# A change to a kernel

A Trainium2 kernel in raw Bass. Each change is traced through the code before it is run; then its result is given, and at the end why.

## The inputs

The reference program's inputs, by name, type and shape:

~~~text
x: float32 [64, 128, 128]
adj: float32 [64, 128, 128]
L0_gnn_widths: float32 [20]
L0_gnn_offsets: float32 [20]
L0_gnn_w_in2f: float32 [128, 128]
L0_gnn_fw1: float32 [20, 128]
L0_gnn_fb1: float32 [128]
L0_gnn_fw2: float32 [128, 128]
L0_gnn_fb2: float32 [128]
L0_gnn_ow1: float32 [128, 128]
L0_gnn_ob1: float32 [128]
L0_gnn_ow2: float32 [128, 128]
L0_gnn_ob2: float32 [128]
L1_gnn_W: float32 [128, 128]
L1_gnn_b: float32 [128]
~~~

## The kernel

This version passes the check below. Parts that the changes do not touch are left out, as marked.

~~~python
import math
from contextlib import ExitStack
import concourse.bass as bass
from concourse import mybir
F32 = mybir.dt.float32
BF16 = mybir.dt.bfloat16
U32 = mybir.dt.uint32
I32 = mybir.dt.int32
ALU = mybir.AluOpType
ACT = mybir.ActivationFunctionType
AX = mybir.AxisListType
B, N, C, R = 64, 128, 128, 20
PAIRS = B // 2
G = 2
TAB = 34
MAIN = 5
SLOTS = G * (MAIN + 1)
GROUPS, PER = SLOTS // 4, 4
RING = 3
UNROLL = 2 * RING
FIRST = 2 * C + 4 + R
PACKED = FIRST + 4 * C
CUTOFF = 5.0
LN2 = math.log(2.0)
CLAMP = 40.0
EPS = 1e-5
MAGIC = 1.5 * 2.0 ** 23
COS = [(-1.0) ** k * (math.pi / 10) ** (2 * k) / math.factorial(2 * k) for k in range(7)]
GRAPH_OF = [0, 0, 0, 0, 0, 0, 1, 1, 1, 1, 1, 1]
def build(nc, x, xT, adj, adjT, weights, biases, out):
    ctx = ExitStack()
    with ctx:
        def sb(name, shape, dt=F32):
            return ctx.enter_context(nc.sbuf_tensor(name, shape, dt))
        def pb(name, shape):
            return ctx.enter_context(nc.psum_tensor(name, shape, F32))
        def sem(name):
            return ctx.enter_context(nc.semaphore(name))
        iota_i = sb("iota_i", [N, N], I32)
        part_i = sb("part_i", [N, 1], I32)
        iota = sb("iota", [N, N])
        part = sb("part", [N, 1])
        part5 = sb("part5", [N, 1])
# ... lines 44 to 67 left out
        ADJ = sb("ADJ", [N, UNROLL, G * N])
        XT = sb("XT", [C, RING, G * N])
        KEY = sb("KEY", [N, G, N])
        KEY2 = sb("KEY2", [N, G, N])
        IDX = sb("IDX", [N, G, 16], U32)
        over = sb("over", [N, G, 16 - MAIN])
        cnt = sb("cnt", [N, RING, G], BF16)
        end = sb("end", [N, G])
        SEL = sb("SEL", [N, G, N])
        SELa = sb("SELa", [N, G, N])
        rel = sb("rel", [N, G])
        mask = sb("mask", [N, G, 16])
        picked = sb("picked", [N, G, 2, 16])
        SV = sb("SV", [N, RING, 2, SLOTS])
        RC = sb("RC", [N, RING, SLOTS])
        VB = sb("VB", [N, SLOTS, 32])
        usq = sb("usq", [N, SLOTS])
        acc = sb("acc", [N, SLOTS])
        live = sb("live", [N, SLOTS])
        YT = sb("YT", [N, RING, 2 * G, C + TAB])
        M0 = sb("M0", [N, RING, G * N])
        YW0 = sb("YW0", [N, RING, G, C])
        SQ = sb("SQ", [N, GROUPS * N])
        FT = sb("FT", [N, RING, GROUPS * N])
        negs = sb("negs", [N, G * N])
        news = sb("news", [N, 8])
        flags = sb("flags", [N, 8])
        E = sb("E", [C, PER, GROUPS * N])
        S = sb("S", [C, RING, PER, GROUPS * N])
        P = sb("P", [N, GROUPS, PER * C])
        OH = sb("OH", [N, SLOTS, N])
        AGG = sb("AGG", [C, G * N])
        X = sb("X", [N, RING, G * C])
        XB = sb("XB", [N, RING, G * C])
        HM = sb("HM", [C, G * N])
        L2 = sb("L2", [C, G * N])
        S2 = sb("S2", [C, G * N])
        Z = sb("Z", [N, G * C])
# ... lines 106 to 111 left out
        ADN = sb("ADN", [N, RING, G * N])
# ... lines 113 to 116 left out
        U = sb("U", [N, G * C])
        V = sb("V", [N, G * C])
        Z2 = sb("Z2", [N, G * C])
        OUT = sb("OUT", [N, RING, G * C])
# ... lines 121 to 130 left out
        H = pb("H", [N, PER, 512])
        Wb = [pb(f"Wb{k}", [N, PER * C]) for k in range(2)]
        AG = pb("AG", [N, 512])
        M = pb("M", [N, 512])
        HH = H[:, :, 0:GROUPS * N]
        T1, T2, T3, T4 = (H[:, k, 0:G * N].rearrange("p (g c) -> p g c", g=G) for k in range(4))
        RANK = M[:, 504:506]
        GO = M[:, 0:G * (C + TAB)].rearrange("p (g c) -> p g c", g=G)
        def pair(t):
            return t.rearrange("p (g c) -> p g c", g=G)
# ... lines 141 to 166 left out
        scat_mm = [sem(f"scat_mm{g}") for g in range(GROUPS)]
# ... lines 168 to 179 left out
        def wait(eng, which, value):
            if not isinstance(value, int) or value > 0:
                eng.wait_ge(which, value)
        block = ctx.enter_context(nc.Block())
        LAG = {"A": 0, "B1": 1, "B2": 2, "C1": 3, "N1": 4, "C2": 4, "N2": 5}
        AHEAD = 2
        def steps(eng, step, lag=LAG["N2"]):
            first = lag + 1
            rolls = (PAIRS - first) // UNROLL
            for t in range(first):
                step(t, t // UNROLL, t % UNROLL)
            with eng.Fori(0, rolls) as q:
                for k in range(UNROLL):
                    c = first + k
                    step(q * UNROLL + c, q + c // UNROLL, c % UNROLL)
            for t in range(first + UNROLL * rolls, PAIRS + lag):
                step(t, t // UNROLL, t % UNROLL)
        def on(t, stage):
            return not isinstance(t, int) or 0 <= t - LAG[stage] < PAIRS
        def w_bank(r, g):
            return (GROUPS * r + g) % 2
        def slot(r, lag=0):
            return (r - lag) % RING
        def turn(cyc, r, lag, ring=RING):
            return cyc * (UNROLL // ring) + (r - lag) // ring, (r - lag) % ring
        def load_a(sp, n, r):
            wait(sp, s["y_mm"], n - 2)
            sp.dma_start(XT[:, slot(r), :], xT[n]).then_inc(loadA[r], 16)
            wait(sp, s["key_ready"], n - 5)
            wait(sp, s["m0_ready"], n - 5)
            wait(sp, s["neg_ready"], n - 5)
            wait(sp, s["a2_mm"], n - 5)
            sp.dma_start(ADJ[:, r, :], adjT[n]).then_inc(loadA[r], 16)
        def load_x(sp, n, r):
            wait(sp, s["xb_ready"], n - 2)
            sp.dma_start(X[:, r, :], x[n]).then_inc(loadX[r], 16)
        def load_d(sp, n, r):
            wait(sp, s["ns_ready"], n - 2)
            sp.dma_start(ADN[:, r, :], adj[n]).then_inc(loadD[r], 16)
        @block.sync
        def _(sp):
            sp.dma_start(ADJ[:, 0, :], adjT[0]).then_inc(loadA[0], 16)
            sp.dma_start(XT[:, 0, :], xT[0]).then_inc(loadA[0], 16)
            sp.dma_start(packed[:, 0:FIRST], weights[:, 0:FIRST]).then_inc(w_dma, 16)
            sp.dma_start(packed[:, FIRST:PACKED], weights[:, FIRST:PACKED]).then_inc(c_dma, 16)
            sp.dma_start(rows[:], biases.partition_broadcast(N)).then_inc(c_dma, 16)
            def step(t, cyc, r):
                def has(lag):
                    return not isinstance(t, int) or 0 <= t - lag < PAIRS
                if has(0) and not (isinstance(t, int) and t == 0):
                    load_a(sp, t, r)
                if has(LAG["B2"]):
                    load_x(sp, t - LAG["B2"], slot(r, LAG["B2"]))
                if has(LAG["C2"]):
                    load_d(sp, t - LAG["C2"], slot(r, LAG["C2"]))
                lag = LAG["N2"] + AHEAD
                if has(lag):
                    rr = turn(cyc, r, lag)[1]
                    wait(sp, s["out_ready"], t - lag + 1)
                    sp.dma_start(out[t - lag], OUT[:, rr, :]).then_inc(stored[rr], 16)
            steps(sp, step, LAG["N2"] + AHEAD)
            for r in range(RING):
                sp.wait_ge(stored[r], 16 * ((PAIRS - r + RING - 1) // RING))
            sp.wait_ge(flag_ready, 1)
            general = sp.value_load(flag_i[0:1, 0:1], min_val=0, max_val=1)
            with sp.If(general > 0):
                with sp.Fori(0, PAIRS) as n:
                    sp.dma_start(ADJ[:, 0, :], adjT[n]).then_inc(g_load, 16)
                    sp.dma_start(ADN[:, 0, :], adj[n]).then_inc(g_load, 16)
                    sp.dma_start(XT[:, 0, :], xT[n]).then_inc(g_load, 16)
# ... lines 250 to 255 left out
        POOL_HOT = range(7, 12)
        def one_hot(eng, q, idx, w):
            return eng.tensor_scalar(OH[:, q, :], iota[:], idx, w, ALU.is_equal, ALU.mult)
        @block.gpsimd
        def _(pool):
# ... lines 261 to 263 left out
            def step(t, cyc, r):
                if on(t, "B2"):
                    wait(pool, scat_mm[1], t - 2)
                    wait(pool, scat_mm[2], t - 2)
                    c, rr = turn(cyc, r, 2)
                    wait(pool, loadX[rr], c * 16 + 16)
                    wait(pool, s["z_ready"], t - 4)
                    nc.gpsimd.tensor_tensor(pair(XB[:, rr, :]), pair(X[:, rr, :]),
                                            ob2_bc.unsqueeze(1).broadcast_to([N, G, C]), ALU.add).then_inc(s["xb_ready"], 1)
                    for q in POOL_HOT:
                        last = one_hot(nc.gpsimd, q, SV[:, rr, 1, q:q + 1], RC[:, rr, q:q + 1])
                        if q % PER == PER - 1:
                            last.then_inc(oh_pool[q // PER], 1)
                if on(t, "C2"):
                    rr = slot(r, 4)
                    wait(pool, s["v_ready"], t - 3)
                    wait(pool, s["out_ready"], t - 4)
                    nc.gpsimd.tensor_tensor(Z2[:], V[:], X1[:, rr, :], ALU.add).then_inc(s["z2_ready"], 1)
                if on(t, "A"):
                    wait(pool, s["slots_ready"], t + 1)
                    val = SV[:, slot(r), 0, :]
                    nc.gpsimd.tensor_tensor(usq[:], val, val, ALU.mult)
                    nc.gpsimd.tensor_scalar(live[:], val, 0.0, None, ALU.is_gt)
                    nc.gpsimd.drain()
                    nc.gpsimd.tensor_scalar(acc[:], usq[:], COS[6], COS[5], ALU.mult, ALU.add)
                    for k in range(4, -1, -1):
                        nc.gpsimd.drain()
                        nc.gpsimd.tensor_tensor(acc[:], acc[:], usq[:], ALU.mult)
                        nc.gpsimd.drain()
                        nc.gpsimd.tensor_scalar(acc[:], acc[:], 1.0, COS[k], ALU.mult, ALU.add)
                    nc.gpsimd.drain()
                    nc.gpsimd.tensor_tensor(acc[:], acc[:], acc[:], ALU.mult)
                    nc.gpsimd.drain()
                    nc.gpsimd.tensor_tensor(RC[:, slot(r), :], acc[:], live[:], ALU.mult).then_inc(s["rc_ready"], 1)
                    if isinstance(t, int) and t == 0:
                        pool.wait_ge(v_setup, 1)
                    wait(pool, s["agg_mm"], t - 2)
                    wait(pool, s["y_ready"], t + 1)
                    nc.gpsimd.tensor_tensor(YW0[:, slot(r), :, :], YT[:, slot(r), 0:2 * G:2, 0:C],
                                            W0_bc[:].unsqueeze(1).broadcast_to([N, G, C]), ALU.mult).then_inc(s["yw0_ready"], 1)
                    nc.gpsimd.drain()
            steps(pool, step)
        def act_rstd(act, q, value, k0, k1):
            act.wait_ge(q["mv_ready"], value)
            nc.scalar.activation(lnv[:, k0:k1, :], mv[:, k0:k1, :, 1], ACT.Ln, bias=EPSC)
            nc.scalar.drain()
            nc.scalar.activation(rstd[:, k0:k1, :], lnv[:, k0:k1, :], ACT.Exp, scale=-0.5).then_inc(q["rs_ready"], 1)
        def act_norm(act, q, value, k, src, dst, done):
            act.wait_ge(q["shift_ready"], value)
            for g in range(G):
                last = nc.scalar.activation(dst[:, g * C:(g + 1) * C], src[:, g * C:(g + 1) * C], ACT.Identity,
                                            bias=shift[:, k, g:g + 1], scale=rstd[:, k, g:g + 1])
            last.then_inc(done, 1)
        def act_rowsum(act, q, n, rr):
            wait(act, q["rn_ready"], n)
            for g in range(G):
                last = nc.scalar.activation(scrap[:, g * N:(g + 1) * N], ADN[:, rr, g * N:(g + 1) * N], ACT.Identity, accum_out=ns[:, g:g + 1])
            last.then_inc(q["ns_ready"], 1)
        def act_a2(act, q, n):
            act.wait_ge(q["a2_mm"], n + 1)
            nc.scalar.copy(pair(A2[:]), T3).then_inc(q["a2_ready"], 1)
        @block.scalar
        def _(act):
            nc.scalar.preload_act_table_set("natural_log_exp_and_others")
            act.wait_ge(v_c0, 1)
            def w0_gauss():
                act.wait_ge(v_c1, 1)
                nc.scalar.activation(f0[:, 0:1], noff_c, ACT.Square)
                nc.scalar.drain()
                nc.scalar.activation(f0[:, 1:2], f0[:, 0:1], ACT.Exp, scale=coef_c).then_inc(a_c1, 1)
            def w0_soft():
                act.wait_ge(v_c2, 1)
                nc.scalar.activation(s0[:, 1:2], s0[:, 0:1], ACT.Exp)
                nc.scalar.drain()
                nc.scalar.activation(s0[:, 2:3], s0[:, 1:2], ACT.Ln, bias=0.5, scale=0.5).then_inc(a_c2, 1)
            def soft(t):
                act.wait_ge(s["ow1_mm"], t - 2)
                nc.scalar.activation(pair(L2[:]), T1, ACT.Exp, bias=OB1, accum_out=news[:, 5:6]).then_inc(s["e2_ready"], 1)
                wait(act, s["ow2_mm"], t - 3)
                act.wait_ge(s["e2_ready"], t - 2)
                nc.scalar.activation(S2[:], L2[:], ACT.Ln, bias=0.5, scale=0.5).then_inc(s["s2_ready"], 1)
            def repeat_values(t, r):
                act.wait_ge(s["slots_ready"], t + 1)
                wait(act, s["bcast_mm"], t)
                nc.scalar.copy(VB[:], SV[:, slot(r), 0, :].unsqueeze(2).broadcast_to([N, SLOTS, 32])).then_inc(s["vb_ready"], 1)
            def overflow_rows(t, r):
                act.wait_ge(s["gather_mm"], t + 1)
                nc.scalar.copy(YT[:, slot(r), 1:2 * G:2, :], GO).then_inc(s["yo_ready"], 1)
            def step(t, cyc, r):
                n1, n2 = on(t, "N1"), on(t, "N2")
                early = isinstance(t, int) and t < 2
                late = isinstance(t, int) and t > PAIRS + 1
                if on(t, "C1"):
                    act.wait_ge(s["agg_mm"], t - 2)
                    wait(act, s["ow1_mm"], t - 3)
                    nc.scalar.copy(AGG[:], AG[:, 0:G * N]).then_inc(s["agg_ready"], 1)
                if on(t, "A") or on(t, "C1"):
                    wait(act, s["flags_ready"], t)
                if on(t, "C1") and late:
                    soft(t)
                if on(t, "A"):
                    c, ra = turn(cyc, r, 0, UNROLL)
                    act.wait_ge(loadA[ra], c * 32 + 32)
                    nc.scalar.activation(negs[:], ADJ[:, ra, :], ACT.Relu, scale=-1.0,
                                         accum_out=news[:, 0:1]).then_inc(s["neg_ready"], 1)
                if on(t, "C2"):
                    c, rr = turn(cyc, r, 4)
                    act.wait_ge(loadD[rr], c * 16 + 16)
                    act_rowsum(act, s, t - 4, rr)
                if on(t, "A"):
                    act.wait_ge(s["y_mm"], t + 1)
                    wait(act, p_ready[2], t - 2)
                    nc.scalar.copy(YT[:, slot(r), 0:2 * G:2, 0:C], pair(M[:, 0:G * C])).then_inc(s["y_ready"], 1)
                if isinstance(t, int) and t == 0:
                    w0_gauss()
                    w0_soft()
                    overflow_rows(t, r)
                if n1 or n2:
                    act_rstd(act, s, t - 3, 0 if n1 else 1, 2 if n2 else 1)
                if on(t, "B1"):
                    act.wait_ge(s["h_mm"], t)
                    nc.scalar.activation(E[:, 0:2, :], HH[:, 0:2, :], ACT.Exp, bias=FB1)
                    if early:
                        overflow_rows(t, r)
                        repeat_values(t, r)
                    act.wait_ge(s["hb_mm"], t)
                    nc.scalar.activation(E[:, 2:PER, :], HH[:, 2:PER, :], ACT.Exp, bias=FB1).then_inc(s["e_ready"], 1)
                if n1:
                    act_norm(act, s, t - 3, 0, Z, X1[:, slot(r, 4), :], s["x1_ready"])
                if n2:
                    c, rr = turn(cyc, r, 5)
                    if not isinstance(t, int) or t - 5 >= RING:
                        act.wait_ge(stored[rr], c * 16)
                    act_norm(act, s, t - 3, 1, Z2, OUT[:, rr, :], s["out_ready"])
                if on(t, "C1") and not late:
                    soft(t)
                if on(t, "C2"):
                    act_a2(act, s, t - 4)
                if on(t, "A") and not early:
                    overflow_rows(t, r)
                if on(t, "B1"):
                    act.wait_ge(s["e_ready"], t)
                    nc.scalar.activation(S[:, slot(r, 1), :, :], E[:], ACT.Ln, bias=0.5, scale=0.5).then_inc(s["s_ready"], 1)
                if on(t, "A"):
                    if not (isinstance(t, int) and t == 1):
                        repeat_values(t, r)
                    act.wait_ge(s["bcast_mm"], t + 1)
                    nc.scalar.activation(SQ[:], M[:, 0:GROUPS * N], ACT.Square, bias=noff_c).then_inc(s["sq_ready"], 1)
                    nc.scalar.drain()
                    nc.scalar.activation(FT[:, slot(r), :], SQ[:], ACT.Exp, scale=coef_c).then_inc(s["f_ready"], 1)
            steps(act, step)
            act.wait_ge(flag_ready, 1)
            general = act.value_load(flag_i[0:1, 0:1], min_val=0, max_val=1)
            with act.If(general > 0):
                with act.Fori(0, PAIRS) as n:
                    act.wait_ge(g_load, n * 64 + 64)
                    for g in range(G):
# ... lines 421 to 442 left out
                act.nop()
        def v_residual(v, q, n, rr):
            v.wait_ge(q["ow2_mm"], n + 1)
            v.wait_ge(q["xb_ready"], n + 1)
            nc.vector.tensor_tensor(pair(Z[:]), T2, pair(XB[:, rr, :]), ALU.add).then_inc(q["z_ready"], 1)
        def v_stats(src, k):
            for g in range(G):
                last = nc.vector.bn_stats(st[:, k, g, :], src[:, g * C:(g + 1) * C])
            return last
        def v_moments(k):
            for g in range(G):
                last = nc.vector.bn_aggr(mv[:, k, g, :], st[:, k, g, :])
            return last
        def v_shift(v, q, value, k0, k1):
            v.wait_ge(q["rs_ready"], value)
            nc.vector.scalar_tensor_tensor(shift[:, k0:k1, :], mv[:, k0:k1, :, 0], -1.0, rstd[:, k0:k1, :],
                                           ALU.mult, ALU.mult).then_inc(q["shift_ready"], 1)
        def v_rn(v, q, n):
            v.wait_ge(q["ns_ready"], n + 1)
            nc.vector.reciprocal(rn[:], ns[:]).then_inc(q["rn_ready"], 1)
        def v_scale(v, q, n):
            v.wait_ge(q["rn_ready"], n + 1)
            v.wait_ge(q["out_mm"], n + 1)
            for g in range(G):
                last = nc.vector.scalar_tensor_tensor(U[:, g * C:(g + 1) * C], T4[:, g, :], rn[:, g:g + 1], bL_bc,
                                                      ALU.mult, ALU.add)
            last.then_inc(q["u_ready"], 1)
        def v_leaky(v, q, n):
            v.wait_ge(q["u_ready"], n + 1)
            nc.vector.scalar_tensor_tensor(V[:], U[:], 0.01, U[:], ALU.mult, ALU.max).then_inc(q["v_ready"], 1)
        @block.vector
        def _(v):
# ... lines 475 to 487 left out
            nc.vector.drain().then_inc(v_c0, 1)
            def columns():
                v.wait_ge(w_dma, 16)
                nc.vector.tensor_scalar(noff_c, noff_c, -1.0, None, ALU.mult)
                nc.vector.tensor_tensor(coef_c, width_c, width_c, ALU.mult)
                nc.vector.tensor_scalar(FB1L, FB1, LN2, None, ALU.subtract)
                nc.vector.tensor_scalar(OB1L, OB1, LN2, None, ALU.subtract)
                nc.vector.drain()
                nc.vector.reciprocal(coef_c, coef_c)
                nc.vector.drain()
                nc.vector.tensor_scalar(coef_c, coef_c, -0.5, None, ALU.mult).then_inc(v_c1, 1)
            def w0_hidden():
                v.wait_ge(pe_c1, 1)
                nc.vector.tensor_scalar(s0[:, 0:1], AG[:, 0:1], FB1, CLAMP, ALU.add, ALU.min).then_inc(v_c2, 1)
            def w0_columns():
                v.wait_ge(a_c2, 1)
                nc.vector.scalar_tensor_tensor(s0[:, 3:4], AG[:, 0:1], FB1L, s0[:, 2:3], ALU.add, ALU.max)
                nc.vector.drain()
                nc.vector.tensor_scalar(S2[:, 0:N], ones[:], s0[:, 3:4], None, ALU.mult).then_inc(v_c2, 1)
            def w0_rows():
                v.wait_ge(c_dma, 32)
                v.wait_ge(pe_c2, 1)
                nc.vector.tensor_tensor(W0_bc[:], AG[:, 0:C], b2_bc, ALU.add)
                nc.vector.drain().then_inc(v_setup, 1)
# ... lines 512 to 532 left out
            def times_y(t, r, rr, g):
                v.wait_ge(w_mm[g], t - 1)
                wait(v, scat_mm[g], t - 2)
                y = YT[:, rr, :, 0:C]
                if g != 1:
                    y = YT[:, rr, g, 0:C].unsqueeze(1).broadcast_to([N, PER, C])
                nc.vector.tensor_tensor(P[:, g, :].rearrange("p (t c) -> p t c", t=PER),
                                        Wb[w_bank(r, g)][:].rearrange("p (t c) -> p t c", t=PER), y, ALU.mult).then_inc(p_ready[g], 1)
            def hot(rr, q):
                last = one_hot(nc.vector, q, SV[:, rr, 1, q:q + 1], RC[:, rr, q:q + 1])
                if q % PER == PER - 1 or q + 1 in POOL_HOT:
                    last.then_inc(oh_ready[q // PER], 1)
            def step(t, cyc, r):
                a, b2, c1, n1, c2, n2 = (on(t, k) for k in ("A", "B2", "C1", "N1", "C2", "N2"))
                late = isinstance(t, int) and t > PAIRS + 1
                ra, rb = slot(r), slot(r, 2)
                tab = YT[:, ra, 0:2 * G:2, C:C + TAB]
                ovt = YT[:, ra, 1:2 * G:2, C:C + TAB]
                c, rd = turn(cyc, r, 0, UNROLL)
                if a:
                    v.wait_ge(loadA[rd], c * 32 + 32)
                    nc.vector.scalar_tensor_tensor(KEY[:], pair(ADJ[:, rd, :]), CUTOFF, pair(ADJ[:, rd, :]),
                                                   ALU.is_lt, ALU.mult).then_inc(s["key_ready"], 1)
                if n1:
                    v.wait_ge(s["z_ready"], t - 3)
                    last = v_stats(Z, 0)
                if n2:
                    v.wait_ge(s["z2_ready"], t - 4)
                    last = v_stats(Z2, 1)
                if n1 or n2:
                    last.then_inc(s["st_ready"], 1)
                if a:
                    v.wait_ge(s["key_ready"], t + 1)
                    wait(v, s["agg_mm"], t - 2)
                    nc.vector.tensor_scalar(M0[:, ra, :], ADJ[:, rd, :], 0.0, None, ALU.is_equal).then_inc(s["m0_ready"], 1)
                    for g in range(G):
                        last = nc.vector.max(tab[:, g, 0:8], KEY[:, g, :])
                    last.then_inc(s["top8_ready"], 1)
                if isinstance(t, int) and t == 0:
                    columns()
                if b2:
                    v.wait_ge(s["rc_ready"], t - 1)
                    wait(v, scat_mm[0], t - 2)
                    hot(rb, 0)
                    if a:
                        v.wait_ge(s["top8_ready"], t + 1)
                    if n1 or n2:
                        v.wait_ge(s["st_ready"], t - 3)
                    hot(rb, 1)
                elif a or n1 or n2:
                    nc.vector.drain()
                if a:
                    for g in range(G):
                        last = nc.vector.match_replace(KEY2[:, g, :], tab[:, g, 0:8], KEY[:, g, :], -1.0)
                    last.then_inc(s["key2_ready"], 1)
                    for g in range(G):
                        nc.vector.max_index(IDX[:, g, 0:8], tab[:, g, 0:8], KEY[:, g, :])
                if isinstance(t, int) and t == 0:
                    w0_hidden()
                if n1:
                    last = v_moments(0)
                if n2:
                    last = v_moments(1)
                if n1 or n2:
                    last.then_inc(s["mv_ready"], 1)
                if b2:
                    if a:
                        v.wait_ge(s["key2_ready"], t + 1)
                    hot(rb, 2)
                elif a:
                    nc.vector.drain()
                if a:
                    for g in range(G):
                        last = nc.vector.max(tab[:, g, 8:16], KEY2[:, g, :])
                    last.then_inc(s["top16_ready"], 1)
                if b2:
                    hot(rb, 3)
                    times_y(t, r, rb, 0)
                if a:
                    v.wait_ge(s["top16_ready"], t + 1)
                    nc.vector.tensor_scalar(over[:], tab[:, :, MAIN:16], 0.0, None, ALU.is_gt).then_inc(s["over_ready"], 1)
                if n1 or n2:
                    v_shift(v, s, t - 3, 0 if n1 else 1, 2 if n2 else 1)
                if c1 and late:
                    wait(v, s["x1_ready"], t - 3)
                    v_residual(v, s, t - 3, slot(r, 3))
                if a:
                    v.wait_ge(s["over_ready"], t + 1)
                    with nc.allow_low_precision(reason="whole numbers up to 11"):
                        nc.vector.tensor_reduce(cnt[:, ra, :], over[:], AX.X, ALU.add).then_inc(s["cnt_ready"], 1)
                if isinstance(t, int) and t == 1:
                    w0_rows()
                if a:
                    for g in range(G):
                        last = nc.vector.max_index(IDX[:, g, 8:16], tab[:, g, 8:16], KEY2[:, g, :])
                    last.then_inc(s["idx_ready"], 1)
                    nc.vector.tensor_copy(news[:, 1:3], tab[:, :, 15])
                if b2:
                    wait(v, scat_mm[1], t - 2)
                    hot(rb, 4)
                if a:
                    v.wait_ge(s["rank_mm"], t + 1)
                    nc.vector.tensor_copy(tab[:, :, 32], RANK).then_inc(s["rank_ready"], 1)
                    v.wait_ge(s["idx_ready"], t + 1)
                    nc.vector.tensor_copy(tab[:, :, 16:32], IDX[:])
                    v.wait_ge(s["rank_ready"], t + 1)
                    nc.vector.tensor_tensor(end[:], tab[:, :, 32], cnt[:, ra, :], ALU.add)
                    for g in range(G):
                        last = nc.vector.tensor_scalar(SELa[:, g, :], iota[:], tab[:, g, 32:33], None, ALU.is_ge)
                    last.then_inc(s["sela_ready"], 1)
                if b2:
                    hot(rb, 5)
                if a:
                    v.wait_ge(s["sela_ready"], t + 1)
                    wait(v, s["gather_mm"], t)
                    for g in range(G):
                        last = nc.vector.scalar_tensor_tensor(SEL[:, g, :], iota[:], end[:, g:g + 1], SELa[:, g, :],
                                                              ALU.is_lt, ALU.mult)
                    last.then_inc(s["sel_ready"], 1)
                    nc.vector.tensor_scalar(news[:, 3:5], end[:], float(N), None, ALU.subtract).then_inc(s["news_ready"], 1)
                if isinstance(t, int) and t == 0:
                    w0_columns()
                if isinstance(t, int) and t == 1:
                    bias_rows()
                if b2:
                    times_y(t, r, rb, 1)
                    hot(rb, 6)
                    times_y(t, r, rb, 2)
                if a or c1:
                    if a:
                        v.wait_ge(s["news_ready"], t + 1)
                        v.wait_ge(s["neg_ready"], t + 1)
                    if c1:
                        v.wait_ge(s["e2_ready"], t - 2)
                    nc.vector.tensor_tensor(flags[:, 0:6], flags[:, 0:6], news[:, 0:6], ALU.max).then_inc(s["flags_ready"], 1)
                if c2:
                    v_rn(v, s, t - 4)
                if c1 and not late:
                    v_residual(v, s, t - 3, slot(r, 3))
                if a:
                    v.wait_ge(s["yo_ready"], t + 1)
                    nc.vector.tensor_scalar(rel[:], ovt[:, :, 32], part5[:, 0:1], -1.0, ALU.subtract, ALU.mult).then_inc(s["rel_ready"], 1)
                    for g, q in ((0, 0), (1, 8)):
                        nc.vector.tensor_copy(SV[:, ra, :, q:q + 4],
                                              tab[:, g, 0:32].rearrange("p (k c) -> p k c", k=2)[:, :, 0:4])
                    nc.vector.tensor_copy(SV[:, ra, :, 4:8:2],
                                          tab[:, :, 0:32].rearrange("p g (k c) -> p k g c", k=2)[:, :, :, 4])
                if a:
                    v.wait_ge(s["rel_ready"], t + 1)
                    nc.vector.tensor_tensor(mask[:], iota[:, 0:16].unsqueeze(1).broadcast_to([N, G, 16]),
                                            rel[:].unsqueeze(2).broadcast_to([N, G, 16]), ALU.is_equal).then_inc(s["mask_ready"], 1)
                if c2:
                    v_scale(v, s, t - 4)
                if a:
                    v.wait_ge(s["mask_ready"], t + 1)
                    nc.vector.tensor_tensor(picked[:], ovt[:, :, 0:32].rearrange("p g (k c) -> p g k c", k=2),
                                            mask[:].unsqueeze(2).broadcast_to([N, G, 2, 16]), ALU.mult).then_inc(s["picked_ready"], 1)
                if c2:
                    wait(v, s["z2_ready"], t - 4)
                    v_leaky(v, s, t - 4)
                if a:
                    v.wait_ge(s["picked_ready"], t + 1)
                    nc.vector.tensor_reduce(SV[:, ra, :, 5:8:2].rearrange("p k g -> p g k"), picked[:],
                                            AX.X, ALU.add).then_inc(s["slots_ready"], 1)
            steps(v, step)
            nc.vector.drain()
            nc.vector.tensor_scalar(flags[:, 5:6], flags[:, 5:6], math.exp(CLAMP), None, ALU.subtract)
            nc.vector.drain()
            nc.vector.tensor_reduce(flag1[:], flags[:], AX.X, ALU.max)
            nc.vector.drain()
            nc.vector.tensor_scalar(flag2[:], flag1[:], 0.0, None, ALU.is_gt).then_inc(flag_v, 1)
            v.wait_ge(flag_pe, 1)
            nc.vector.tensor_scalar(flag_i[:], M[0:1, 0:1], 0.0, None, ALU.is_gt).then_inc(flag_ready, 1)
            v.wait_ge(flag_ready, 1)
            general = v.value_load(flag_i[0:1, 0:1], min_val=0, max_val=1)
            with v.If(general > 0):
                with v.Fori(0, PAIRS) as n:
                    v.wait_ge(g_load, n * 64 + 64)
                    nc.vector.tensor_scalar(g_k[:], ADJ[:, 0, :], 0.1, MAGIC, ALU.mult, ALU.add)
                    nc.vector.drain()
                    nc.vector.tensor_scalar(g_k[:], g_k[:], MAGIC, None, ALU.subtract)
                    nc.vector.drain()
                    nc.vector.scalar_tensor_tensor(g_u[:], g_k[:], -10.0, ADJ[:, 0, :], ALU.mult, ALU.add)
# ... lines 716 to 732 left out
                    for g in range(G):
                        with v.Fori(0, N // PER) as i:
# ... lines 735 to 745 left out
                            nc.vector.scalar_tensor_tensor(S[:, 0, :, 0:N], H[:, :, 0:N], FB1L, E[:, :, 0:N],
                                                           ALU.add, ALU.max).then_inc(gs["s"], 1)
                            v.wait_ge(gs["y_ready"], n * 2 + (g + 1))
                            v.wait_ge(gs["w_mm"], m + 1)
# ... lines 750 to 759 left out
                    v.wait_ge(gs["l2_ready"], n + 1)
                    nc.vector.scalar_tensor_tensor(pair(S2[:]), T1, OB1L, pair(L2[:]), ALU.add, ALU.max).then_inc(gs["s2_ready"], 1)
                    v_residual(v, gs, n, 0)
                    nc.vector.drain()
# ... lines 764 to 777 left out
                v.nop()
        def mm(o, w, m, start=True, stop=True):
            return nc.tensor.matmul(o, w, m, start=start, stop=stop)
        def pe_ow1(pe, q, n):
            for g in range(G):
                last = mm(T1[:, g, :], ow1s, AGG[:, g * N:(g + 1) * N])
            last.then_inc(q["ow1_mm"], 1)
        def pe_ow2(pe, q, n):
            pe.wait_ge(q["s2_ready"], n + 1)
            for g in range(G):
                last = mm(T2[:, g, :], S2[:, g * N:(g + 1) * N], ow2s)
            last.then_inc(q["ow2_mm"], 1)
        def pe_agg2(pe, q, n, rr, ra):
            pe.wait_ge(q["x1_ready"], n + 1)
            for g in range(G):
                last = mm(T3[:, g, :], X1[:, rr, g * C:(g + 1) * C], ADJ[:, ra, g * N:(g + 1) * N])
            last.then_inc(q["a2_mm"], 1)
        def pe_out(pe, q, n):
            pe.wait_ge(q["a2_ready"], n + 1)
            for g in range(G):
                last = mm(T4[:, g, :], A2[:, g * N:(g + 1) * N], WTs)
            last.then_inc(q["out_mm"], 1)
        def filter_out(rr, g, src, W):
            mm(W, ones_h[:], b2_rows[:].rearrange("p t c -> p (t c)"), stop=False)
            for t in range(PER):
                last = mm(W[:, t * C:(t + 1) * C], src[:, rr, t, g * N:(g + 1) * N], fw2s, start=False, stop=(t == PER - 1))
            return last
        @block.tensor
        def _(pe):
            pe.wait_ge(v_c0, 1)
            pe.wait_ge(w_dma, 16)
            def keep_warm(count):
                for _ in range(count):
                    mm(Wb[1][:], ones_h[:], ones_h[:].unsqueeze(1).broadcast_to([N, PER, N]))
            def w0_out():
                pe.wait_ge(v_c2, 2)
                pe.wait_ge(c_dma, 32)
                mm(AG[:, 0:C], S2[:, 0:N], fw2s).then_inc(pe_c2, 1)
            def hidden(rr, i0, i1):
                for i in range(i0, i1):
                    last = mm(H[:, i, 0:GROUPS * N], fw1s[32 * i:32 * i + R, :], FT[32 * i:32 * i + R, rr, :])
                return last
            def w_group(t, r, rr, g):
                pe.wait_ge(s["s_ready"], t - 1)
                if g == 2:
                    pe.wait_ge(p_ready[0], t - 1)
                else:
                    wait(pe, p_ready[g + 1], t - 2)
                filter_out(rr, g, S, Wb[w_bank(r, g)][:]).then_inc(w_mm[g], 1)
            def scatter(t, rr, g):
                pe.wait_ge(p_ready[g], t - 1)
                if PER * g not in POOL_HOT:
                    pe.wait_ge(oh_ready[g], t - 1)
                if PER * g + PER - 1 in POOL_HOT:
                    pe.wait_ge(oh_pool[g], t - 1)
                for i in range(PER):
                    q = PER * g + i
                    h = GRAPH_OF[q]
                    if q == MAIN + 1:
                        zeros(t, rr, 0)
                    last = mm(AG[:, h * N:(h + 1) * N], P[:, g, i * C:(i + 1) * C], OH[:, q, :],
                              start=(q in (0, MAIN + 1)), stop=False)
                last.then_inc(scat_mm[g], 1)
            def zeros(t, rr, h):
                return mm(AG[:, h * N:(h + 1) * N], YW0[:, rr, h, :], M0[:, rr, h * N:(h + 1) * N], start=False)
            def rank(t, r):
                pe.wait_ge(s["cnt_ready"], t + 1)
                pe.wait_ge(s["y_ready"], t + 1)
                mm(RANK, upper[:], cnt[:, slot(r), :]).then_inc(s["rank_mm"], 1)
            def gather(t, r):
                pe.wait_ge(s["sel_ready"], t + 1)
                pe.wait_ge(s["rank_ready"], t + 1)
                for g in range(G):
                    last = mm(GO[:, g, :], SEL[:, g, :], YT[:, slot(r), 2 * g, :])
                last.then_inc(s["gather_mm"], 1)
            def step(t, cyc, r):
                early = isinstance(t, int) and t < 2
                late = isinstance(t, int) and t > PAIRS + 1
                r1, r2, r4 = slot(r, 1), slot(r, 2), slot(r, 4)
                if isinstance(t, int) and t == 2:
                    pe.wait_ge(v_setup, 2)
                if on(t, "B2"):
                    w_group(t, r, r2, 0)
                if on(t, "A"):
                    c, ra = turn(cyc, r, 0, UNROLL)
                    pe.wait_ge(loadA[ra], c * 32 + 32)
                    wait(pe, s["sq_ready"], t)
                    for g in range(G):
                        last = mm(M[:, g * C:(g + 1) * C], XT[:, slot(r), g * N:(g + 1) * N], win)
                    last.then_inc(s["y_mm"], 1)
                wait(pe, s["z_ready"], min(t - 3, PAIRS) if isinstance(t, int) else t - 3)
                wait(pe, s["u_ready"], t - 4)
                if early:
                    if t == 0:
                        pe.wait_ge(a_c1, 1)
                        mm(AG[:, 0:1], fw1s[0:R, :], f0[0:R, 1:2]).then_inc(pe_c1, 1)
                    rank(t, r)
                    if t == 0:
                        keep_warm(0)
                        gather(t, r)
                        w0_out()
                        keep_warm(4)
                if on(t, "B1"):
                    pe.wait_ge(s["f_ready"], t)
                    hidden(r1, 0, 2).then_inc(s["h_mm"], 1)
                if on(t, "B2"):
                    w_group(t, r, r2, 1)
                if early:
                    if t == 1:
                        gather(t, r)
                if on(t, "B1"):
                    hidden(r1, 2, PER).then_inc(s["hb_mm"], 1)
                if on(t, "B2"):
                    wait(pe, s["agg_ready"], t - 2)
                    scatter(t, r2, 0)
                if on(t, "A") and not early:
                    rank(t, r)
                if on(t, "B1") and (on(t, "C1") or on(t, "C2")):
                    pe.wait_ge(s["e_ready"], t)
                if on(t, "C1"):
                    pe.wait_ge(s["agg_ready"], t - 2)
                    pe_ow1(pe, s, t - 3)
                    if late:
                        pe_ow2(pe, s, t - 3)
                if on(t, "C2"):
                    pe_agg2(pe, s, t - 4, r4, turn(cyc, r, 4, UNROLL)[1])
                if on(t, "B2"):
                    w_group(t, r, r2, 2)
                if on(t, "A") and not early:
                    gather(t, r)
                if on(t, "C1") and not late:
                    pe_ow2(pe, s, t - 3)
                if on(t, "C2"):
                    pe_out(pe, s, t - 4)
                if on(t, "B2"):
                    pe.wait_ge(s["yw0_ready"], t - 1)
                    pe.wait_ge(s["m0_ready"], t - 1)
                    scatter(t, r2, 1)
                if on(t, "B2"):
                    scatter(t, r2, 2)
                if on(t, "A"):
                    pe.wait_ge(s["yo_ready"], t + 1)
                    pe.wait_ge(s["vb_ready"], t + 1)
                    for g in range(GROUPS):
                        src = VB[:, PER * g:PER * g + PER, :].rearrange("p t r -> p (t r)")
                        last = nc.tensor.transpose(M[:, g * N:(g + 1) * N], src, ident[:])
                    last.then_inc(s["bcast_mm"], 1)
                if early:
                    keep_warm(2 if t == 0 else 6)
                if on(t, "B2"):
                    zeros(t, r2, 1).then_inc(s["agg_mm"], 1)
            steps(pe, step)
            pe.wait_ge(flag_v, 1)
            mm(M[0:1, 0:1], flag2[:], ones[:, 0:1]).then_inc(flag_pe, 1)
            pe.wait_ge(flag_ready, 1)
            general = pe.value_load(flag_i[0:1, 0:1], min_val=0, max_val=1)
            with pe.If(general > 0):
                with pe.Fori(0, PAIRS) as n:
                    pe.wait_ge(g_load, n * 64 + 64)
                    for g in range(G):
                        mm(M[:, 0:C], XT[:, 0, g * N:(g + 1) * N], win).then_inc(gs["y_mm"], 1)
                        with pe.Fori(0, N // PER) as i:
                            m = n * (G * N // PER) + i + g * (N // PER)
# ... lines 941 to 944 left out
                            for k in range(PER):
                                last = mm(H[:, k, 0:N], fw1s[32 * k:32 * k + R, :], FT[32 * k:32 * k + R, 0, 0:N])
                            last.then_inc(gs["h_mm"], 1)
                            pe.wait_ge(gs["s"], m + 1)
# ... lines 949 to 959 left out
def kernel(**inputs):
# ... lines 961 to 964 left out
    def pairs(a):
        return a.reshape(PAIRS, G, N, N).transpose(0, 2, 1, 3).reshape(PAIRS, N, G * N)
    def col(a):
        return a.reshape(-1, 1)
    given = {k.replace("_gnn", ""): _np.asarray(v) for k, v in inputs.items()}
    x, adj, fw1 = given["x"], given["adj"], given["L0_fw1"]
    def strips(a, fill):
        return _np.pad(a, ((0, 32 - R), (0, 0)), constant_values=fill)[None].repeat(N // 32, 0).reshape(N, a.shape[1])
# ... lines 973 to 985 left out
    for name, a in layouts.items():
        a = _np.ascontiguousarray(a)
        arrays[f"in_{name}"] = a
        args.append(nc.dram_tensor(f"in_{name}", a.shape, _mybir.dt.from_np(a.dtype), kind="ExternalInput").ap())
    args.append(nc.dram_tensor("result", (PAIRS, N, G * C), _mybir.dt.float32, kind="ExternalOutput").ap())
# ... lines 991 to 995 left out
~~~

## The check

Each version is built for the chip and then run in the instruction-level simulator with its race detector on. The run must end, and the outputs must be finite and agree with the reference within bounds. A version can fail by a data race, a semaphore race, a deadlock, NaN or inf, wrong values, a read of memory that it has not written, or a refusal by the build. The simulator fills memory that was never written with NaN and refuses most reads of bytes that still belong to an earlier tile.

## Change 1, to the kernel above

~~~diff
--- before.py
+++ after.py
@@ -85,7 +85,7 @@
         acc = sb("acc", [N, SLOTS])
         live = sb("live", [N, SLOTS])
         YT = sb("YT", [N, RING, 2 * G, C + TAB])
-        M0 = sb("M0", [N, RING, G * N])
+        M0 = sb("M0", [N, UNROLL, G * N])
         YW0 = sb("YW0", [N, RING, G, C])
         SQ = sb("SQ", [N, GROUPS * N])
         FT = sb("FT", [N, RING, GROUPS * N])
@@ -395,12 +395,12 @@
                     if not isinstance(t, int) or t - 5 >= RING:
                         act.wait_ge(stored[rr], c * 16)
                     act_norm(act, s, t - 3, 1, Z2, OUT[:, rr, :], s["out_ready"])
+                if on(t, "A") and not early:
+                    overflow_rows(t, r)
                 if on(t, "C1") and not late:
                     soft(t)
                 if on(t, "C2"):
                     act_a2(act, s, t - 4)
-                if on(t, "A") and not early:
-                    overflow_rows(t, r)
                 if on(t, "B1"):
                     act.wait_ge(s["e_ready"], t)
                     nc.scalar.activation(S[:, slot(r, 1), :, :], E[:], ACT.Ln, bias=0.5, scale=0.5).then_inc(s["s_ready"], 1)
@@ -544,7 +544,6 @@
                     last.then_inc(oh_ready[q // PER], 1)
             def step(t, cyc, r):
                 a, b2, c1, n1, c2, n2 = (on(t, k) for k in ("A", "B2", "C1", "N1", "C2", "N2"))
-                late = isinstance(t, int) and t > PAIRS + 1
                 ra, rb = slot(r), slot(r, 2)
                 tab = YT[:, ra, 0:2 * G:2, C:C + TAB]
                 ovt = YT[:, ra, 1:2 * G:2, C:C + TAB]
@@ -553,6 +552,29 @@
                     v.wait_ge(loadA[rd], c * 32 + 32)
                     nc.vector.scalar_tensor_tensor(KEY[:], pair(ADJ[:, rd, :]), CUTOFF, pair(ADJ[:, rd, :]),
                                                    ALU.is_lt, ALU.mult).then_inc(s["key_ready"], 1)
+                if n1:
+                    wait(v, s["x1_ready"], t - 4)
+                    v_residual(v, s, t - 4, slot(r, 4))
+                if n2:
+                    v_rn(v, s, t - 5)
+                    v_scale(v, s, t - 5)
+                if a:
+                    v.wait_ge(s["key_ready"], t + 1)
+                    wait(v, s["agg_mm"], t - 5)
+                    nc.vector.tensor_scalar(M0[:, rd, :], ADJ[:, rd, :], 0.0, None, ALU.is_equal).then_inc(s["m0_ready"], 1)
+                if n2:
+                    wait(v, s["z2_ready"], t - 5)
+                    v_leaky(v, s, t - 5)
+                if isinstance(t, int) and t == 0:
+                    columns()
+                if a:
+                    for g in range(G):
+                        last = nc.vector.max(tab[:, g, 0:8], KEY[:, g, :])
+                    last.then_inc(s["top8_ready"], 1)
+                if b2:
+                    v.wait_ge(s["rc_ready"], t - 1)
+                    wait(v, scat_mm[0], t - 2)
+                    hot(rb, 0)
                 if n1:
                     v.wait_ge(s["z_ready"], t - 3)
                     last = v_stats(Z, 0)
@@ -561,19 +583,7 @@
                     last = v_stats(Z2, 1)
                 if n1 or n2:
                     last.then_inc(s["st_ready"], 1)
-                if a:
-                    v.wait_ge(s["key_ready"], t + 1)
-                    wait(v, s["agg_mm"], t - 2)
-                    nc.vector.tensor_scalar(M0[:, ra, :], ADJ[:, rd, :], 0.0, None, ALU.is_equal).then_inc(s["m0_ready"], 1)
-                    for g in range(G):
-                        last = nc.vector.max(tab[:, g, 0:8], KEY[:, g, :])
-                    last.then_inc(s["top8_ready"], 1)
-                if isinstance(t, int) and t == 0:
-                    columns()
                 if b2:
-                    v.wait_ge(s["rc_ready"], t - 1)
-                    wait(v, scat_mm[0], t - 2)
-                    hot(rb, 0)
                     if a:
                         v.wait_ge(s["top8_ready"], t + 1)
                     if n1 or n2:
@@ -613,9 +623,6 @@
                     nc.vector.tensor_scalar(over[:], tab[:, :, MAIN:16], 0.0, None, ALU.is_gt).then_inc(s["over_ready"], 1)
                 if n1 or n2:
                     v_shift(v, s, t - 3, 0 if n1 else 1, 2 if n2 else 1)
-                if c1 and late:
-                    wait(v, s["x1_ready"], t - 3)
-                    v_residual(v, s, t - 3, slot(r, 3))
                 if a:
                     v.wait_ge(s["over_ready"], t + 1)
                     with nc.allow_low_precision(reason="whole numbers up to 11"):
@@ -658,6 +665,18 @@
                     times_y(t, r, rb, 1)
                     hot(rb, 6)
                     times_y(t, r, rb, 2)
+                if a:
+                    v.wait_ge(s["yo_ready"], t + 1)
+                    nc.vector.tensor_scalar(rel[:], ovt[:, :, 32], part5[:, 0:1], -1.0, ALU.subtract, ALU.mult).then_inc(s["rel_ready"], 1)
+                    for g, q in ((0, 0), (1, 8)):
+                        nc.vector.tensor_copy(SV[:, ra, :, q:q + 4],
+                                              tab[:, g, 0:32].rearrange("p (k c) -> p k c", k=2)[:, :, 0:4])
+                    nc.vector.tensor_copy(SV[:, ra, :, 4:8:2],
+                                          tab[:, :, 0:32].rearrange("p g (k c) -> p k g c", k=2)[:, :, :, 4])
+                if a:
+                    v.wait_ge(s["rel_ready"], t + 1)
+                    nc.vector.tensor_tensor(mask[:], iota[:, 0:16].unsqueeze(1).broadcast_to([N, G, 16]),
+                                            rel[:].unsqueeze(2).broadcast_to([N, G, 16]), ALU.is_equal).then_inc(s["mask_ready"], 1)
                 if a or c1:
                     if a:
                         v.wait_ge(s["news_ready"], t + 1)
@@ -665,31 +684,10 @@
                     if c1:
                         v.wait_ge(s["e2_ready"], t - 2)
                     nc.vector.tensor_tensor(flags[:, 0:6], flags[:, 0:6], news[:, 0:6], ALU.max).then_inc(s["flags_ready"], 1)
-                if c2:
-                    v_rn(v, s, t - 4)
-                if c1 and not late:
-                    v_residual(v, s, t - 3, slot(r, 3))
-                if a:
-                    v.wait_ge(s["yo_ready"], t + 1)
-                    nc.vector.tensor_scalar(rel[:], ovt[:, :, 32], part5[:, 0:1], -1.0, ALU.subtract, ALU.mult).then_inc(s["rel_ready"], 1)
-                    for g, q in ((0, 0), (1, 8)):
-                        nc.vector.tensor_copy(SV[:, ra, :, q:q + 4],
-                                              tab[:, g, 0:32].rearrange("p (k c) -> p k c", k=2)[:, :, 0:4])
-                    nc.vector.tensor_copy(SV[:, ra, :, 4:8:2],
-                                          tab[:, :, 0:32].rearrange("p g (k c) -> p k g c", k=2)[:, :, :, 4])
-                if a:
-                    v.wait_ge(s["rel_ready"], t + 1)
-                    nc.vector.tensor_tensor(mask[:], iota[:, 0:16].unsqueeze(1).broadcast_to([N, G, 16]),
-                                            rel[:].unsqueeze(2).broadcast_to([N, G, 16]), ALU.is_equal).then_inc(s["mask_ready"], 1)
-                if c2:
-                    v_scale(v, s, t - 4)
                 if a:
                     v.wait_ge(s["mask_ready"], t + 1)
                     nc.vector.tensor_tensor(picked[:], ovt[:, :, 0:32].rearrange("p g (k c) -> p g k c", k=2),
                                             mask[:].unsqueeze(2).broadcast_to([N, G, 2, 16]), ALU.mult).then_inc(s["picked_ready"], 1)
-                if c2:
-                    wait(v, s["z2_ready"], t - 4)
-                    v_leaky(v, s, t - 4)
                 if a:
                     v.wait_ge(s["picked_ready"], t + 1)
                     nc.vector.tensor_reduce(SV[:, ra, :, 5:8:2].rearrange("p k g -> p g k"), picked[:],
@@ -824,7 +822,7 @@
                 else:
                     wait(pe, p_ready[g + 1], t - 2)
                 filter_out(rr, g, S, Wb[w_bank(r, g)][:]).then_inc(w_mm[g], 1)
-            def scatter(t, rr, g):
+            def scatter(t, r, g):
                 pe.wait_ge(p_ready[g], t - 1)
                 if PER * g not in POOL_HOT:
                     pe.wait_ge(oh_ready[g], t - 1)
@@ -834,12 +832,12 @@
                     q = PER * g + i
                     h = GRAPH_OF[q]
                     if q == MAIN + 1:
-                        zeros(t, rr, 0)
+                        zeros(r, 0)
                     last = mm(AG[:, h * N:(h + 1) * N], P[:, g, i * C:(i + 1) * C], OH[:, q, :],
                               start=(q in (0, MAIN + 1)), stop=False)
                 last.then_inc(scat_mm[g], 1)
-            def zeros(t, rr, h):
-                return mm(AG[:, h * N:(h + 1) * N], YW0[:, rr, h, :], M0[:, rr, h * N:(h + 1) * N], start=False)
+            def zeros(r, h):
+                return mm(AG[:, h * N:(h + 1) * N], YW0[:, slot(r, 2), h, :], M0[:, (r - 2) % UNROLL, h * N:(h + 1) * N], start=False)
             def rank(t, r):
                 pe.wait_ge(s["cnt_ready"], t + 1)
                 pe.wait_ge(s["y_ready"], t + 1)
@@ -887,11 +885,15 @@
                         gather(t, r)
                 if on(t, "B1"):
                     hidden(r1, 2, PER).then_inc(s["hb_mm"], 1)
+                if on(t, "A") and not early:
+                    rank(t, r)
                 if on(t, "B2"):
                     wait(pe, s["agg_ready"], t - 2)
-                    scatter(t, r2, 0)
+                    scatter(t, r, 0)
+                if on(t, "B2"):
+                    w_group(t, r, r2, 2)
                 if on(t, "A") and not early:
-                    rank(t, r)
+                    gather(t, r)
                 if on(t, "B1") and (on(t, "C1") or on(t, "C2")):
                     pe.wait_ge(s["e_ready"], t)
                 if on(t, "C1"):
@@ -902,19 +904,15 @@
                 if on(t, "C2"):
                     pe_agg2(pe, s, t - 4, r4, turn(cyc, r, 4, UNROLL)[1])
                 if on(t, "B2"):
-                    w_group(t, r, r2, 2)
-                if on(t, "A") and not early:
-                    gather(t, r)
+                    pe.wait_ge(s["yw0_ready"], t - 1)
+                    pe.wait_ge(s["m0_ready"], t - 1)
+                    scatter(t, r, 1)
                 if on(t, "C1") and not late:
                     pe_ow2(pe, s, t - 3)
                 if on(t, "C2"):
                     pe_out(pe, s, t - 4)
                 if on(t, "B2"):
-                    pe.wait_ge(s["yw0_ready"], t - 1)
-                    pe.wait_ge(s["m0_ready"], t - 1)
-                    scatter(t, r2, 1)
-                if on(t, "B2"):
-                    scatter(t, r2, 2)
+                    scatter(t, r, 2)
                 if on(t, "A"):
                     pe.wait_ge(s["yo_ready"], t + 1)
                     pe.wait_ge(s["vb_ready"], t + 1)
@@ -925,7 +923,7 @@
                 if early:
                     keep_warm(2 if t == 0 else 6)
                 if on(t, "B2"):
-                    zeros(t, r2, 1).then_inc(s["agg_mm"], 1)
+                    zeros(r, 1).then_inc(s["agg_mm"], 1)
             steps(pe, step)
             pe.wait_ge(flag_v, 1)
             mm(M[0:1, 0:1], flag2[:], ones[:, 0:1]).then_inc(flag_pe, 1)
~~~

### Trace

1. The hunks, in order.
- `M0` grows from `RING` (3) to `UNROLL` (6) slots.
- Act: `overflow_rows` moves before `soft` and `act_a2`.
- Vector: `late` goes. `v_residual` moves to the top of a step with pair t-4. `v_rn`, `v_scale` and `v_leaky` move there with pair t-5.
- The `M0` write uses `rd` and waits `agg_mm` t-5. `columns()` now precedes top8, and `hot(rb, 0)` precedes the stats.
- The SV, rel and mask work moves before flags.
- PE: `scatter` and `zeros` take `r`. `rank`, `w_group` 2 and `gather` move earlier, and scatter 1 moves before `pe_ow2`.

2. Space: `M0` grows by 3·256·4 = 3072 bytes. The printed large tensors come to roughly 100 KiB per partition. Part of the list is left out, so no exact total can be formed.

3. `M0` indices. Vector writes `M0[:, rd, :]` with `rd = turn(cyc, r, 0, 6)[1] = r`. `zeros` reads `(r - 2) % UNROLL`. Pair 0 is written in slot 0 and read at t=2 (r=2) from slot 0. Pair 5 is in slot 5, read at t=7 (r=1): (1-2)%6 = 5. `YW0` still uses `slot(r, 2)`; for r=1 that is 2, and 5%3 = 2. Reuse: step t overwrites pair t-6, whose last read gives `agg_mm` t-5, exactly the new wait. The read side has `m0_ready` t-1.

4. Did the old `agg_mm` t-2 wait guard anything else on Vector? Candidates are the three-slot rings that Vector writes.
- `SV[:, ra]` of pair t overwrites pair t-3, read by Pool's `one_hot` for q 7 to 11. `times_y(..., 2)` precedes the SV copies and waits `scat_mm[2]` t-2; that scatter waited `oh_pool[2]`. Act's `VB` read of pair t-3 precedes the `yo_ready` t+1 increment on Act.
- `tab` of pair t-3 is read by `gather`; Vector waited `gather_mm` t-1 in step t-1. Pool's `YW0` reads only columns 0:C, disjoint from C:C+TAB.
- Act's y columns have Act's own `agg_mm` t-2 and `p_ready[2]` t-2.

5. Residual. At t=4: `x1_ready` 0 is skipped, then `ow2_mm` 1 (PE step 3) and `xb_ready` 1 (Pool step 2). `z_ready` becomes 1, and stats wait `z_ready` t-3 = 1. In general `wait(v, x1_ready, t-4)` covers Act's read of Z for pair t-5. XB pair t-4 is replaced by pair t-1 at Pool step t+1, which waits `z_ready` t-3. The last is t = 67, pair 63, since PAIRS = 32 would be the real count: correction, B = 64 gives PAIRS = 32, so the last is t = 35, pair 31. Every pair runs once.

6. Scale and leaky. At t=5, pair 0: `ns_ready` 1 from Act step 4, and `out_mm` 1 from PE step 4. The RAW links keep their waits `rn_ready` and `u_ready`. Writing V for pair t-5 waits `z2_ready` t-5, Pool's read of pair t-6. Act's next rowsum waits `rn_ready` t-4, which this step supplies early. The last is t=36, pair 31; `steps` runs Vector through PAIRS+4 = 36.

7. Does Pool's C2 now close a cycle? Pool step t waits `v_ready` t-3, supplied at the top of Vector step t+1. To get there Vector finishes step t, which needs `rc_ready` t-1 (Pool step t-2) and `oh_pool` only through PE. PE scatter 1 of step t needs Pool's B2 of step t, which precedes Pool's C2. Pool step t-1 C2 needs `v_ready` t-4, given at the top of Vector step t. That top needs `xb_ready` t-3 (Pool step t-2) and PE and Act work of step t-1. Stats then wait `z2_ready` t-4: Pool step t-1, whose C2 needs that `v_ready` and `out_ready` t-5 from Act step t-1. No cycle. At the end Pool step 35 waits `v_ready` 32 and Vector step 36 gives it before its stats wait.

8. PE waits `z_ready` t-3 and `u_ready` t-4 before `hidden`. Both come from the top of Vector step t, which needs no PE work of step t. At t=35, `z_ready` 32 needs `ow2_mm` 32 from PE step 34, the late branch. At t=36 `min` holds 32, and `u_ready` 32 comes from pair 31.

9. PSUM banks. Vector reads T2 (bank H1) and T4 (H3) later than before; can PE write meanwhile? Hidden, ow2 and out of step t all follow the two waits. T1's Act read precedes `s2_ready`, hence ow2 and `z_ready`; T3's precedes `a2_ready`, hence out and `u_ready`. The Trainium skill states that two engines on one bank and quadrant collide, so this ordering is what matters, and the waits supply it.

10. PE order is now rank, scatter 0, w_group 2, gather, ow1, agg2, scatter 1, ow2, out, scatter 2. `rank` needs `cnt_ready` t+1; in a steady step Vector reaches it needing only pair t's load, `w_mm[0]`, Act's `rs_ready` and earlier steps. Act's rstd needs `y_mm`, already issued. `gather` needs `sel_ready`, which Vector issues before `times_y` 1 and 2. `w_group` 2 waits `p_ready[0]`, whose bank it reuses: (3r+2)%2 = 3r%2. M: rank waits `y_ready`, gather waits `rank_ready`, transpose waits `yo_ready`.

11. Act and Vector crosswise: Vector waits `yo_ready`, then `e2_ready` t-2. Act gives overflow first and soft next. Overflow needs gather, which precedes ow1 on PE; soft needs ow1, which needs only `e_ready` and `agg_ready`, both given by then. `act_a2` needs agg2, which needs `x1_ready`, given before overflow. Scatter 1 needs hot 6 and p 1, issued before Vector's `yo_ready` wait. At t=34 Act's soft runs first; PE ow1 needs `z_ready` 31 and `u_ready` 30, both from Vector's top. Closed.

12. Vector read after write: the Trainium skill says that a semaphore or an intervening op removes the stale read it measured; here the pairs rest on a wait or an explicit drain. top8 to match_replace keeps `top8_ready` or the drain; stats to moments keep `st_ready` or the drain (t=34 to 36 use the drain). rel to mask to picked keep their waits. `late` has no remaining Vector use in the printed step. `columns()` at t=0 needs only `w_dma`, and Act's `v_c1` still arrives.

13. The general path and `bias_rows` are partly left out; the verdict does not rest on them. The riskiest new access is the delayed T2 and T4 reads against PE's `hidden` writes, closed by PE's `wait(pe, s["z_ready"], ...)` and `wait(pe, s["u_ready"], t - 4)`. The riskiest new order is Pool's `v_ready` across steps, closed in step 7. No fault was found, so the forecast is a pass.

Verdict before the run: it passes the check (chance of passing: 88 in 100).

### Result

The version passed the check.

## Why change 1 passed

A near version failed with a data race:

~~~text
RaceCondition: Single-core race (core 0)
READ(Z) without proper synchronization with prior op WRITE(Z) which is DVE instruction #1778, but this READ is only synchronized with DVE instructions through #1776.
Prior Instruction I-3200 : DVE TensorTensor wait:S[xb_ready]>=32 out=[dt.float32@Z_set:[[256, 128], [1, 256]]] in=[dt.float32@H_set+512:[[2048, 128], [1, 256]], dt.float32@XB_set+256:[[768, 128], [1, 256]]] op=AluOpType.add  update:S[z_ready]++1
[cut]
~~~

From that version to this one (the hunks that bear on the fault; 9 others are left out):

~~~diff
--- before.py
+++ after.py
@@ -554,4 +554,5 @@
                                                    ALU.is_lt, ALU.mult).then_inc(s["key_ready"], 1)
                 if n1:
+                    wait(v, s["x1_ready"], t - 4)
                     v_residual(v, s, t - 4, slot(r, 4))
                 if n2:
~~~

The most fragile place is Vector's moved `v_residual(v, s, t - 4, slot(r, 4))`, which overwrites the single buffer `Z` while Act's `act_norm` may still read the previous pair. The line that holds it is `wait(v, s["x1_ready"], t - 4)`.

In steady steps another order exists. PE's `pe_agg2` in step t-1 waits `x1_ready` for pair t-5 before `pe_ow2` raises `ow2_mm` for pair t-4, and the residual waits for that. At PE step 34 `late` is true, so `pe_ow2` runs before `pe_agg2`. Act's late `soft` likewise runs before its `act_norm`. Pair 31's residual at Vector step 35 then has no order after Act's read of pair 30 in step 34.

The near version lacks the wait. Its message names the write with `S[xb_ready]>=32` and `XB_set+256`: pair 31, slot 1. The reader's line is cut; likely it is Act's `act_norm` of pair 30. Here the wait asks for `x1_ready` 31, which closes that pair. The kernel before the change had `wait(v, s["x1_ready"], t - 3)` at step 34, under `c1 and late`. The deciding rule, that an overwrite must be ordered after another engine's read, comes from the code's waits and the message.

On a chip. No chip run of this version is shown, and a pass in the simulator leaves that open.

The trace in hindsight. The forecast was right. Step 5 decided it: the `x1_ready` wait "covers Act's read of Z for pair t-5". It did not say why the wait is needed: only for pair 31 does the late PE order remove the other ordering. Step 5 first wrote "The last is t = 67, pair 63"; the fact, put right in the same sentence, is t = 35, pair 31, since `PAIRS` is 32. Step 13 ranked the T2 and T4 reads as riskiest; the near run points to `Z` instead. The recounted values in steps 7, 8 and 11 hold, and the pass agrees with their finding of no cycle. Step 2's total and step 13's general path rest partly on left-out lines.

To carry over. When a write to a single buffer moves across steps of a software pipeline, check its order after the other engine's last read in the drain steps too, where a `late` branch may reverse the issue order that protected the steady steps.
